# A change to a kernel

A Trainium2 kernel in Tile for eight cores. Each change is traced through the code before it is run; then its result is given, and at the end why.

## The inputs

From the reference program:

~~~python
kernel_name = 'mk_conv_seq_d2_conv_nhwc512_r4_9a4b52'
~~~

The reference program's inputs, by name, type and shape, before any split over the cores:

~~~text
x: bfloat16 [8, 56, 56, 128]
L0_conv_mlp_h1_w: bfloat16 [896, 448]
L0_conv_mlp_w1_w: bfloat16 [896, 448]
L0_conv_mlp_c_w: bfloat16 [128, 128]
L0_conv_reweight_h_w: bfloat16 [128, 128]
L0_conv_reweight_w_w: bfloat16 [128, 128]
L0_conv_param_h: bfloat16 [1, 448]
L0_conv_param_w: bfloat16 [1, 448]
L1_conv_wq: bfloat16 [128, 128]
L1_conv_bq: bfloat16 [128]
L1_conv_wk: bfloat16 [128, 128]
L1_conv_bk: bfloat16 [128]
L1_conv_wv: bfloat16 [128, 128]
L1_conv_bv: bfloat16 [128]
L1_conv_wo: bfloat16 [128, 128]
L1_conv_bo: bfloat16 [128]
L1_conv_ln_gamma: bfloat16 [128]
L1_conv_ln_beta: bfloat16 [128]
L1_conv_spatial_bias: bfloat16 [59, 59]
~~~

## The kernel

This version passes the check below. Lines that stand in the diff are not repeated here, as marked.

~~~python
import numpy as np
import ml_dtypes
import concourse.bass as bass
import concourse.tile as tile
from concourse import mybir
from contextlib import ExitStack
BF = mybir.dt.bfloat16
F16 = mybir.dt.float16
F32 = mybir.dt.float32
ACTF = mybir.ActivationFunctionType
ALU = mybir.AluOpType
PSUM = bass.MemoryType.PSUM
ENG = mybir.EngineType
H = 56
W = 56
C = 128
NG = 8
NF = 112
TOK = H * W
QC = 448
NCHUNK = TOK // QC
def input_shard_spec():
    return {"x": (("core_a", "core_b", "hbm"), None, None, None)}
def _constants():
    t = np.arange(448)
    ke = np.arange(226, 449, 2)
    ko = np.arange(225, 449, 2)
    cst = np.zeros((512, 4, NF), np.float64)
    for grp, ks in ((0, ke), (2, ko)):
        ang = 2 * np.pi * ((np.outer(t, ks)) % 896) / 896.0
        cst[:448, grp, :] = np.cos(ang)
        cst[:448, grp + 1, :] = -np.sin(ang)
    cst = cst.reshape(4, 128, 4, NF).transpose(1, 0, 2, 3)
    n = np.arange(448)
    dst = np.zeros((NF, 4, 448), np.float64)
    for grp, ks in ((0, ke), (2, ko)):
        ang = 2 * np.pi * ((np.outer(ks, 2 * n)) % 896) / 896.0
        wgt = np.where(ks == 448, 0.5, 1.0)[:, None]
        dst[:, grp, :] = -wgt * np.cos(ang)
        dst[:, grp + 1, :] = wgt * np.sin(ang)
    sel = np.zeros((128, 2, 56), np.float64)
    for hh in range(2):
        for w in range(56):
            sel[hh * 64 + w, hh, w] = 1.0
    b16 = ml_dtypes.bfloat16
    fold = np.concatenate([sel[:, 0] + sel[:, 1], sel[:, 0] - sel[:, 1]], axis=1)
    ident = np.concatenate([sel[:, 0], sel[:, 1]], axis=1)
    eye = np.eye(128)
# ... lines 49 to 55 stand in the diff
        small.astype(b16),
    )
NT = ((0, 128), (128, 96), (224, 128), (352, 96))
def kernel(tc, ins, outs):
    nc = tc.nc
    with ExitStack() as st:
        _body(tc, nc, ins, outs[0], st)
def _body(tc, nc, ins, out, st):
    cst_np, dst_np, small_np = _constants()
    cst_d = nc.inline_tensor(cst_np, name="dft_fwd")
    dst_d = nc.inline_tensor(dst_np, name="dft_inv")
    small_d = nc.inline_tensor(small_np, name="sel_small")
    x = ins["x"]
    xt = x.tensor if isinstance(x, bass.AP) else x
    x_off = x.offset if isinstance(x, bass.AP) else 0
    def xap(off, dims):
# ... lines 72 to 82 stand in the diff
    vH = keep.tile([128, 2, 8, 32], BF, name="vH")
    x1T = keep.tile([128, TOK], BF, name="x1T")
    x1k = keep.tile([128, TOK], BF, name="x1k")
    EA = keep.tile([128, 104, 88], BF, name="EA")
    EB = keep.tile([128, 104, 56], BF, name="EB")
    EH = keep.tile([128, 56, 56], BF, name="EH")
    woP = keep.tile([128, 2, 128], BF, name="woP")
    gam = keep.tile([112, 128], BF, name="gam")
    bet = keep.tile([112, 128], BF, name="bet")
# ... lines 92 to 100 stand in the diff
    l0w = pro.enter_context(tc.tile_pool(name="l0w", bufs=2))
    ps = pro.enter_context(tc.tile_pool(name="psp", bufs=8, space=PSUM))
# ... lines 103 to 115 stand in the diff
    sb = ins["L1_conv_spatial_bias"]
    nc.sync.dma_start(out=X[0][0:64], in_=xap(0, [[C, 64], [RS, 28], [1, C]]))
    nc.scalar.dma_start(out=X[0][64:120], in_=xap(28 * RS, [[C, 56], [RS, 28], [1, C]]))
    nc.gpsimd.dma_start(out=X[0][120:128], in_=xap(0, [[C, 8], [RS, 28], [1, C]]))
    nc.gpsimd.dma_start(out=small[:], in_=small_d[:, :])
    nc.sync.dma_start(
        out=frow[:, 0:59], in_=sb[:, 0:1].rearrange("a b -> b a"), allow_slow_non_contiguous=True
    )
    nc.sync.dma_start(out=X[1][0:56], in_=xap(0, [[RS, 56], [C, 28], [1, C]]))
    nc.scalar.dma_start(out=X[1][64:120], in_=xap(28 * C, [[RS, 56], [C, 28], [1, C]]))
    nc.gpsimd.dma_start(out=X[1][56:64], in_=xap(0, [[RS, 8], [C, 28], [1, C]]))
    nc.gpsimd.dma_start(out=X[1][120:128], in_=xap(0, [[RS, 8], [C, 28], [1, C]]))
    nc.scalar.dma_start(out=cst[:].rearrange("p a b c -> p (a b c)"), in_=cst_d[:, :])
    nc.gpsimd.dma_start(out=par[:, 0, :], in_=ins["L0_conv_param_h"][:, :])
    nc.gpsimd.dma_start(
        out=par[:, 1, :].rearrange("p (g h) -> p g h", g=8),
        in_=ins["L0_conv_param_w"][:, :].rearrange("p (h g) -> p g h", g=8),
        allow_slow_non_contiguous=True,
    )
# ... lines 135 to 175 stand in the diff
    nc.gpsimd.dma_start(out=bet[:], in_=ins["L1_conv_ln_beta"][:].partition_broadcast(112))
    nc.gpsimd.memset(ones[:], 1.0)
    nc.gpsimd.memset(neghalf[:], -0.5)
    nc.gpsimd.memset(wqk[:], 0.0)
    nc.gpsimd.memset(woP[:], 0.0)
    for g in range(2):
        for i in range(4):
            r0 = 64 * g + 16 * i
            nc.gpsimd.dma_start(
                out=woP[32 * i : 32 * i + 16, g, :], in_=ins["L1_conv_wo"][r0 : r0 + 16, :]
            )
    nc.gpsimd.memset(vA[:], 0.0)
    nc.gpsimd.memset(vH[:], 0.0)
    nc.gpsimd.memset(vA[:, :, :, 16:17], 1.0)
    nc.gpsimd.memset(vH[0:64, 0, :, 16:17], 1.0)
    nc.gpsimd.memset(vH[64:128, 1, :, 16:17], 1.0)
    flip = [0]
    def evac(o, i):
        flip[0] ^= 1
        if flip[0]:
            nc.vector.tensor_copy(o, i)
        else:
            nc.scalar.copy(o, i)
    Xg = [l0.tile([128, 8, 28 * 16], BF, name=f"Xg{b}") for b in range(2)]
    for b in range(2):
        for q in range(2):
            o = Xg[b][:, 4 * q : 4 * q + 4].rearrange("p g (j s) -> p g j s", s=16)
            i = X[b][:, :, 64 * q : 64 * q + 64].rearrange("p j (g s) -> p g j s", s=16)
            if q == 0:
                nc.vector.tensor_copy(o, i)
            else:
                nc.scalar.copy(o, i)
    tok = [None, None]
    U = [l0.tile([128, 4, 2, 448], F16, name=f"U{b}", tag=f"u{b}") for b in range(2)]
    rec = [l0.tile([128, 4, 512], BF, name=f"rec{b}") for b in range(2)]
    mlpT = [l0.tile([128, 4, 896], BF, name=f"mlpT{b}") for b in range(2)]
    hsb = [l0.tile([112, 4, 448], BF, name=f"hs{b}") for b in range(2)]
    abT = l0.tile([128, 2, 56], F32, name="abT")
    xT = l0.tile([128, TOK], BF, name="xT")
    thr = l0.tile([112, 2, 448], F32, name="thr")
    wT = l0.tile([128, 2, 128], BF, name="wT")
    wc = l0.tile([128, 128], F16, name="wc")
    for b in range(2):
        nc.gpsimd.memset(rec[b][:, :, 448:512], 0.0)
    def hview(ap, j):
        return ap.rearrange("p (hh j i w) -> p j i hh w", hh=2, j=7, i=4)[:, j]
    def wview(ap, j):
        return ap.rearrange("p (h ww j i) -> p j i ww h", ww=2, j=7, i=4)[:, j]
    def fold_in(b):
        for gh in range(2):
            for kt in range(4):
                rows_ = 128 if kt < 3 else 64
                p = bank()
                for gi in range(4):
                    nc.tensor.matmul(
                        p[:rows_, gi * 112 : gi * 112 + 112],
                        lhsT=Xg[b][:, 4 * gh + gi, 128 * kt : 128 * kt + rows_],
                        rhs=fold,
                        start=True,
                        stop=True,
                    )
                evac(
                    U[b][:rows_, kt].rearrange("p s (g w) -> p g s w", g=8)[:, 4 * gh : 4 * gh + 4],
                    p[:rows_, :448].rearrange("p (g s w) -> p g s w", g=4, s=2),
                )
    def thresholds():
        for b in range(2):
            p = bank()
            nc.tensor.matmul(p[:112, :448], lhsT=ones[:, 0:112], rhs=par[:, b, :], start=True, stop=True)
            nc.vector.tensor_scalar_max(thr[:, b, :], p[:112, :448], 0.0)
            nc.gpsimd.tensor_tensor(thr[:, b, :], thr[:, b, :], thr[:, b, :], op=ALU.mult)
    def small_weights():
        for i in range(2):
            p = bank(BF, (128, 128))
            nc.tensor.transpose(p[:], wsm[:, i, :], eye)
            evac(wT[:, i, :], p[:])
        p = bank()
# ... lines 253 to 278 stand in the diff
            for ob in range(7):
                nc.tensor.transpose(
                    p[:nn, ob * 128 : ob * 128 + 128], mlp[b][:, ob, n0 : n0 + nn], eye
                )
            evac(mlpT[b][:nn, nt, :], p[:nn, :])
    def x_transpose():
        for j in range(7):
            p = bank()
            for i in range(4):
                nc.tensor.matmul(
                    p[:, i * 112 : i * 112 + 112], lhsT=X[0][:, 4 * j + i, :], rhs=ident, start=True, stop=True
                )
            evac(hview(xT[:], j), p[:, :448].rearrange("p (i hh w) -> p i hh w", i=4, hh=2))
    def spectrum(b):
        hs = hsb[b]
        for par_i in range(2):
            pr = bank()
            pi = bank()
            for ri, pp in enumerate((pr, pi)):
                for kt in range(4):
                    rows_ = 128 if kt < 3 else 64
                    nc.tensor.matmul(
                        pp[:112, :448],
                        lhsT=cst[:rows_, kt, 2 * par_i + ri, :],
                        rhs=U[b][:rows_, kt, par_i, :],
                        start=kt == 0,
                        stop=kt == 3,
                    )
            s0 = l0w.tile([112, 448], F32, name="s0", tag="s0")
            s1 = l0w.tile([112, 448], F32, name="s1", tag="s1")
            nc.scalar.activation(s0[:], pr[:112, :448], ACTF.Square)
            nc.scalar.activation(s1[:], pi[:112, :448], ACTF.Square)
            nc.vector.tensor_add(s0[:], s0[:], s1[:])
            nc.vector.tensor_tensor(s1[:], s0[:], thr[:, b, :], op=ALU.is_lt)
            for ri, pp in enumerate((pr, pi)):
                nc.vector.scalar_tensor_tensor(
                    hs[:, 2 * par_i + ri, :], pp[:112, :448], 1.0 / 448.0, s1[:], op0=ALU.mult, op1=ALU.mult
                )
    def inverse(b):
        for nt, (n0, nn) in enumerate(NT):
            p = bank()
            for grp in range(4):
                nc.tensor.matmul(
                    p[:nn, :448],
                    lhsT=dst[:, grp, n0 : n0 + nn],
                    rhs=hsb[b][:, grp, :],
                    start=grp == 0,
                    stop=False,
                )
            hh = nt // 2
            t0 = 2 * (n0 - 224 * hh)
            for g in range(8):
                nc.tensor.matmul(
                    p[:nn, g * 56 : g * 56 + 56],
                    lhsT=Xg[b][:, g, t0 : t0 + 2 * nn : 2],
                    rhs=ident[:, hh * 56 : hh * 56 + 56],
                    start=False,
                    stop=g == 7,
                )
            evac(rec[b][:nn, nt, 0:448], p[:nn, :448])
    def mix(b):
        tok[b] = l0.tile([128, 28, C], BF, name=f"tok{b}", tag=f"mt{b}")
        for g in range(8):
            p = bank()
            for nt, (n0, nn) in enumerate(NT):
                for hh in range(2):
                    nc.tensor.matmul(
                        p[64 * hh : 64 * hh + 64, :448],
                        lhsT=rec[b][:nn, nt, 56 * g : 56 * g + 64],
                        rhs=mlpT[b][:nn, nt, 448 * hh : 448 * hh + 448],
                        start=nt == 0,
                        stop=nt == 3,
                    )
            evac(tok[b][:, :, 16 * g : 16 * g + 16], p[:, :448].rearrange("p (j s) -> p j s", s=16))
    def means(b):
        pm = bank()
        k = 0
        for src in (X[b], tok[b]):
            for j in range(28):
                nc.tensor.matmul(pm[:, :56], lhsT=src[:, j, :], rhs=fold[:, 0:56], start=k == 0, stop=k == 55)
                k += 1
        mT = l0w.tile([128, 56], BF, name="mT", tag="mT")
        nc.scalar.mul(mT[:], pm[:, :56], 1.0 / 56.0)
        pa = bank()
        nc.tensor.matmul(pa[:, :56], lhsT=wT[:, b, :], rhs=mT[:], start=True, stop=True)
        nc.scalar.copy(abT[:, b, :], pa[:, :56])
    def pre_sum(b, j, view):
        p = bank()
        nc.tensor.matmul(p[:, :448], lhsT=wc[:], rhs=view(xT[:], j), start=True, stop=False)
        for i in range(4):
            nc.tensor.matmul(
                p[:, i * 112 : i * 112 + 112], lhsT=tok[b][:, 4 * j + i, :], rhs=ident, start=False, stop=i == 3
            )
        return p[:, :448].rearrange("p (i hh w) -> p i hh w", i=4, hh=2)
    fold_in(0)
    thresholds()
    fold_in(1)
    spectrum(0)
    mlp_transpose(0)
    spectrum(1)
    small_weights()
    inverse(0)
    x_transpose()
    mix(0)
    mlp_transpose(1)
    inverse(1)
    means(0)
    A = l0.tile([128, TOK], BF, name="A", tag="u0")
    tB = l0.tile([128, TOK], BF, name="tB", tag="u1")
    for j in range(7):
        nc.scalar.copy(hview(A[:], j), pre_sum(0, j, hview))
    mix(1)
    for j in range(7):
        src = pre_sum(1, j, wview)
        sc = abT[:, 0, :].rearrange("p (ww j i) -> p j i ww", ww=2, j=7)[:, j].unsqueeze(3).to_broadcast([128, 4, 2, 56])
        nc.vector.tensor_tensor(wview(tB[:], j), src, sc, op=ALU.mult)
    means(1)
    for j in range(7):
        sl = slice(j * QC, j * QC + QC)
        av = A[:, sl].rearrange("p (h w) -> p h w", h=8)
        nc.gpsimd.tensor_tensor(
            av, av, abT[:, 1, 8 * j : 8 * j + 8].unsqueeze(2).to_broadcast([128, 8, 56]), op=ALU.mult
        )
        nc.vector.tensor_add(x1T[:, sl], A[:, sl], tB[:, sl])
        xv = x1T[:, sl].rearrange("p (a w) -> p a w", a=8)
        nc.vector.tensor_copy(
            x1k[:, 384 * j : 384 * j + 384].rearrange("p (t a b) -> p a t b", t=3, a=8),
            xv[:, :, 0:48].rearrange("p a (t b) -> p a t b", t=3)[:, :, :, ::-1],
        )
        nc.scalar.copy(
            x1k[:, 2688 + 64 * j : 2752 + 64 * j].rearrange("p (a b) -> p a b", a=8), xv[:, :, 48:56][:, :, ::-1]
        )
    def make_k(pb, j, g):
        sl = slice(j * QC, j * QC + QC)
        p = pb()
# ... lines 414 to 427 stand in the diff
            kt = t0 + i
            nc.tensor.matmul(
                p[:, i * 128 : i * 128 + 128],
                lhsT=x1k[:, 128 * kt : 128 * kt + 128],
                rhs=wqkv[:, 2, :],
                start=True,
                stop=True,
            )
        nc.vector.tensor_tensor(
            vA[:, t0 : t0 + 4, :, 0:16],
            p[:, :512].rearrange("p (t h d) -> p t h d", t=4, h=8),
            bvb[:].rearrange("p (h d) -> p h d", h=8).unsqueeze(1).to_broadcast([128, 4, 8, 16]),
            op=ALU.add,
        )
    def make_vh(pb):
        p = pb()
        for i in range(2):
            nc.tensor.matmul(
                p[64 * i : 64 * i + 64, 0:128], lhsT=x1k[:, 3072:3136], rhs=wqkv[:, 2, :], start=True, stop=True
            )
        for i in range(2):
            nc.vector.tensor_tensor(
                vH[64 * i : 64 * i + 64, i, :, 0:16],
                p[64 * i : 64 * i + 64, 0:128].rearrange("p (h d) -> p h d", h=8),
                bvb[64 * i : 64 * i + 64].rearrange("p (h d) -> p h d", h=8),
                op=ALU.add,
            )
    make_q(bank, 0, 0)
    make_k(bank, 0, 0)
    make_k(bank, 1, 0)
# ... lines 458 to 467 stand in the diff
    for c in range(NCHUNK):
        units += [(c, 0, kt, i) for kt in range(24) for i in range(4)]
        units += [(c, 2, 24, i) for i in range(4)]
        units += [(c, 1, kt, i) for kt in range(24) for i in range(4)]
    steps = [units[n : n + 3] for n in range(0, len(units), 3)]
    po_of = {}
    ctx_of = {}
    pm_of = {}
    jobs = []
    def window(kt, c):
        if kt < 21:
            hb, wc_ = kt // 3, kt % 3
            dh = 8 * c - 8 * hb + 48
            dw = 32 - 16 * wc_
            return EA[:, dh : dh + 8, dw : dw + 56]
        dh = 8 * c - 16 * (kt - 21) + 48
        return EB[:, dh : dh + 8, :]
    def front(n):
        grp = steps[n]
        nu = len(grp)
        sp = pS.tile([128, 3, 512], F32, name="sp", tag="sp")
        pr = wk.tile([128, 3, QC], BF, name="pr", tag="pr")
        pm = wk.tile([128, 3, QC], BF, name="pm", tag="pm", bufs=5)
        for u, (c, g, kt, i) in enumerate(grp):
            q0 = c * QC
            if g < 2:
                nc.tensor.matmul(
                    sp[:, u, :QC],
                    lhsT=kT[g][32 * i : 32 * i + 32, 128 * kt : 128 * kt + 128],
                    rhs=qT[g][32 * i : 32 * i + 32, q0 : q0 + QC],
                    start=True,
                    stop=True,
                )
            else:
                for gg in range(2):
                    for hf in range(2):
                        nc.tensor.matmul(
                            sp[64 * hf : 64 * hf + 64, u, 224 * gg : 224 * gg + 224],
                            lhsT=kT[gg][32 * i : 32 * i + 32, 3072:3136],
                            rhs=qT[gg][32 * i : 32 * i + 32, q0 + 224 * hf : q0 + 224 * hf + 224],
                            start=True,
                            stop=True,
                        )
        nc.scalar.activation(pr[:, :nu, :], sp[:, :nu, :QC], ACTF.Exp, scale=0.25)
        u = 0
        while u < nu:
            v = u
            while v < nu and grp[v][:3] == grp[u][:3]:
                v += 1
            c, g, kt, _ = grp[u]
            if g < 2:
                nc.vector.tensor_tensor(
                    pm[:, u:v, :].rearrange("p u (r w) -> p u r w", r=8),
                    pr[:, u:v, :].rearrange("p u (r w) -> p u r w", r=8),
                    window(kt, c).unsqueeze(1).to_broadcast([128, v - u, 8, 56]),
                    op=ALU.mult,
                )
            else:
                nc.vector.tensor_tensor(
                    pm[:, u:v, :].rearrange("p u (x r w) -> p (u x) r w", x=2, r=4),
                    pr[:, u:v, :].rearrange("p u (x r w) -> p (u x) r w", x=2, r=4),
                    EH[:, 8 * c : 8 * c + 4, :].unsqueeze(1).to_broadcast([128, 2 * (v - u), 4, 56]),
                    op=ALU.mult,
                )
            u = v
        pm_of[n] = pm
    def po_tile(c, g):
        if (c, g) not in po_of:
            po_of[(c, g)] = pO.tile([128, 512], F32, name="po", tag=f"po{g}")
        return po_of[(c, g)]
    def back(n):
        pm = pm_of.pop(n)
        for u, (c, g, kt, i) in enumerate(steps[n]):
            if g < 2:
                nc.tensor.matmul(
                    po_tile(c, g)[32 * i : 32 * i + 32, :QC],
                    lhsT=vA[:, kt, 4 * g + i, :],
                    rhs=pm[:, u, :],
                    start=g == 0 and kt == 0,
                    stop=g == 1 and kt == 23,
# ... lines 548 to 554 stand in the diff
                        nc.tensor.matmul(
                            po_tile(c, gg)[32 * i : 32 * i + 32, 224 * hf : 224 * hf + 224],
                            lhsT=vH[:, hf, 4 * gg + i, :],
                            rhs=pm[:, u, 224 * gg : 224 * gg + 224],
                            start=gg == 1 and hf == 0,
                            stop=gg == 0 and hf == 1,
# ... lines 561 to 584 stand in the diff
                lhsT=rc[:, 4 * t : 4 * t + 4].rearrange("p i d -> p (i d)"),
                rhs=eye[:112, :112],
                start=True,
# ... lines 588 to 636 stand in the diff
            y[:],
# ... lines 638 to 657 stand in the diff
            if j < 6:
                items.append(lambda j=j: make_v(pb, 4 * j))
        items.append(lambda: make_vh(pb))
        items.append(lambda: make_q(pb, 0, 1))
        for j in (6, 0, 1, 2, 3, 4, 5):
            items.append(lambda j=j: make_k(pb, j, 1))
# ... lines 664 to 669 stand in the diff
            active.append([0, jobs.pop(0)])
        for e in list(active):
            if e[0] > 0:
                e[0] -= 1
                if e[0] > 0:
                    continue
            try:
                e[0] = next(e[1])
# ... lines 678 to 683 stand in the diff
            if n < len(steps):
                front(n)
            if n >= LAG:
                back(n - LAG)
# ... lines 688 to 690 stand in the diff
~~~

## The check

Each version is built for the chip and then run in the instruction-level simulator with its race detector on. The run must end, and the outputs must be finite and agree with the reference within bounds. A version can fail by a data race, a semaphore race, a deadlock, NaN or inf, wrong values, a read of memory that it has not written, or a refusal by the build. The simulator fills memory that was never written with NaN and refuses most reads of bytes that still belong to an earlier tile. Tile gives a tile its slot at its first write; tiles of one tag take their slots in the order in which the code first writes them, while other ready work may be reordered; a deadlock over slots is found when the kernel is built.

## Change 1, to the kernel above

~~~diff
--- before.py
+++ after.py
@@ -49,7 +49,10 @@
     s4 = np.zeros((128, 4))
     for i in range(4):
         s4[32 * i + 16, i] = 1.0
-    small = np.concatenate([fold, ident, eye, s4], axis=1)
+    hsel = np.zeros((128, 32))
+    for i in range(4):
+        hsel[32 * i : 32 * i + 16, i] = 1.0
+    small = np.concatenate([fold, ident, eye, s4, hsel], axis=1)
     return (
         np.ascontiguousarray(cst.reshape(128, -1)).astype(np.float16),
         dst.reshape(NF, -1).astype(np.float16),
@@ -72,11 +75,12 @@
         return bass.AP(xt, x_off + off, dims)
     keep = st.enter_context(tc.tile_pool(name="keep", bufs=1))
     RS = W * C
-    small = keep.tile([128, 356], BF, name="small")
+    small = keep.tile([128, 388], BF, name="small")
     fold = small[:, 0:112]
     ident = small[:, 112:224]
     eye = small[:, 224:352]
     s4 = small[:, 352:356]
+    hsel = small[:, 356:388]
     qT = [keep.tile([128, TOK], BF, name=f"qT{g}") for g in range(2)]
     kT = [keep.tile([128, TOK], BF, name=f"kT{g}") for g in range(2)]
     vA = keep.tile([128, 24, 8, 32], BF, name="vA")
@@ -92,9 +96,13 @@
     bvb = keep.tile([128, 128], BF, name="bvb")
     rows = keep.tile([1, 128], BF, name="rows")
     ones = keep.tile([1, 448], BF, name="ones")
+    frow = keep.tile([1, 128], BF, name="frow")
+    lim = keep.tile([1, 2], F32, name="lim")
+    nmax = keep.tile([128, 8], F32, name="nmax")
+    flag = keep.tile([128, 1], mybir.dt.int32, name="flag")
     wqk = keep.tile([128, 2, 2, 4, 32], BF, name="wqk")
     wqkv = keep.tile([128, 3, 128], BF, name="wqkv")
-    bcol = keep.tile([128, 2, 2], F32, name="bcol")
+    bcol = keep.tile([128, 2], F32, name="bcol")
     neghalf = keep.tile([112, 4], F32, name="neghalf")
     pro = ExitStack()
     l0 = pro.enter_context(tc.tile_pool(name="l0", bufs=1))
@@ -103,13 +111,12 @@
     def bank(dt=F32, shape=(128, 512)):
         return ps.tile(list(shape), dt, name="bank", tag="bank")
     X = [l0.tile([128, 28, C], BF, name=f"X{b}") for b in range(2)]
-    frow = l0.tile([1, 128], BF, name="frow")
     par = l0.tile([1, 2, 448], BF, name="par")
     cst = l0.tile([128, 4, 4, NF], F16, name="cst")
     dst = l0.tile([NF, 4, 448], F16, name="dst")
     mlp = [l0.tile([128, 7, 448], BF, name=f"mlp{b}", tag=f"mt{b}") for b in range(2)]
     wsm = l0.tile([128, 3, 128], BF, name="wsm")
-    brow = l0.tile([1, 2, 128], BF, name="brow")
+    brow = l0.tile([1, 128], BF, name="brow")
     mlp_names = ("L0_conv_mlp_h1_w", "L0_conv_mlp_w1_w")
     def mlp_load(eng, b):
         eng.dma_start(out=mlp[b][:], in_=ins[mlp_names[b]][:, :].rearrange("(a p) i -> p a i", p=128))
@@ -135,41 +142,46 @@
     mlp_load(nc.scalar, 0)
     nc.scalar.dma_start(out=dst[:].rearrange("p a b -> p (a b)"), in_=dst_d[:, :])
     mlp_load(nc.scalar, 1)
+    def build_tables(row, tag, pool):
+        fe_d = nc.dram_tensor(f"fe_{tag}", [128], BF)
+        f2_d = nc.dram_tensor(f"f2_{tag}", [127, 112], BF)
+        nc.sync.dma_start(out=fe_d[:].unsqueeze(0), in_=row[:])
+        f2 = pool.tile([64, 112], BF, name="f2")
+        nc.sync.dma_start(out=f2[:, 55:112], in_=bass.AP(fe_d, 0, [[1, 64], [1, 57]]))
+        nc.vector.tensor_copy(f2[:, 0:55], f2[:, 110:55:-1])
+        nc.sync.dma_start(out=bass.AP(f2_d, 63 * 112, [[112, 64], [1, 112]]), in_=f2[:])
+        nc.sync.dma_start(
+            out=bass.AP(f2_d, 62 * 112, [[56, 2], [-112, 63], [1, 56]]),
+            in_=bass.AP(f2_d, 64 * 112, [[56, 2], [112, 63], [1, 56]]),
+        )
+        def f2ap(x0, y0, dims):
+            return bass.AP(f2_d, (63 + x0) * 112 + 55 + y0, dims)
+        for a in range(8):
+            nc.sync.dma_start(
+                out=EA[16 * a : 16 * a + 16], in_=f2ap(-48 - a, -47, [[1, 16], [112, 104], [1, 88]])
+            )
+        for a in range(16):
+            nc.sync.dma_start(
+                out=EB[8 * a : 8 * a + 8], in_=f2ap(-48 - a, -55, [[1, 8], [112, 104], [1, 56]])
+            )
+        for a in range(16):
+            off = -48 - a if a < 8 else -44 - (a - 8)
+            nc.sync.dma_start(
+                out=EH[8 * a : 8 * a + 8], in_=f2ap(off, -55, [[1, 8], [112, 56], [1, 56]])
+            )
     fe = l0.tile([1, 128], BF, name="fe")
     nc.vector.tensor_copy(frow[:, 59:128], frow[:, 58:59].to_broadcast([1, 69]))
     nc.scalar.activation(fe[:], frow[:], ACTF.Exp)
-    fe_d = nc.dram_tensor("fe_scratch", [128], BF)
-    f2_d = nc.dram_tensor("f2_scratch", [127, 112], BF)
-    nc.sync.dma_start(out=fe_d[:].unsqueeze(0), in_=fe[:])
-    f2 = l0.tile([64, 112], BF, name="f2")
-    nc.sync.dma_start(out=f2[:, 55:112], in_=bass.AP(fe_d, 0, [[1, 64], [1, 57]]))
-    nc.vector.tensor_copy(f2[:, 0:55], f2[:, 110:55:-1])
-    nc.sync.dma_start(out=bass.AP(f2_d, 63 * 112, [[112, 64], [1, 112]]), in_=f2[:])
-    nc.sync.dma_start(
-        out=bass.AP(f2_d, 62 * 112, [[56, 2], [-112, 63], [1, 56]]),
-        in_=bass.AP(f2_d, 64 * 112, [[56, 2], [112, 63], [1, 56]]),
-    )
-    def f2ap(x0, y0, dims):
-        return bass.AP(f2_d, (63 + x0) * 112 + 55 + y0, dims)
-    for a in range(8):
-        nc.sync.dma_start(
-            out=EA[16 * a : 16 * a + 16], in_=f2ap(-48 - a, -47, [[1, 16], [112, 104], [1, 88]])
-        )
-    for a in range(16):
-        nc.sync.dma_start(
-            out=EB[8 * a : 8 * a + 8], in_=f2ap(-48 - a, -55, [[1, 8], [112, 104], [1, 56]])
-        )
-    for a in range(16):
-        off = -48 - a if a < 8 else -44 - (a - 8)
-        nc.sync.dma_start(
-            out=EH[8 * a : 8 * a + 8], in_=f2ap(off, -55, [[1, 8], [112, 56], [1, 56]])
-        )
+    nc.vector.tensor_reduce(lim[:, 0:1], frow[:], axis=mybir.AxisListType.X, op=ALU.max, apply_absolute_value=True)
+    nc.vector.tensor_scalar(lim[:, 0:1], lim[:, 0:1], -3.9, 3.9 * 75.0, op0=ALU.mult, op1=ALU.add)
+    nc.vector.tensor_scalar_max(lim[:, 0:1], lim[:, 0:1], 0.0)
+    nc.vector.tensor_tensor(lim[:, 1:2], lim[:, 0:1], lim[:, 0:1], op=ALU.mult)
+    build_tables(fe, "exp", l0)
     for i, nm in enumerate(("L0_conv_reweight_h_w", "L0_conv_reweight_w_w", "L0_conv_mlp_c_w")):
         nc.gpsimd.dma_start(out=wsm[:, i, :], in_=ins[nm][:, :])
     for i, nm in enumerate(("L1_conv_wq", "L1_conv_wk", "L1_conv_wv")):
         nc.gpsimd.dma_start(out=wqkv[:, i, :], in_=ins[nm][:, :])
-    for i, nm in enumerate(("L1_conv_bq", "L1_conv_bk")):
-        nc.gpsimd.dma_start(out=brow[:, i, :], in_=ins[nm][:].unsqueeze(0))
+    nc.gpsimd.dma_start(out=brow[:], in_=ins["L1_conv_bq"][:].unsqueeze(0))
     nc.gpsimd.dma_start(out=rows[:], in_=ins["L1_conv_bo"][:].unsqueeze(0))
     nc.gpsimd.dma_start(out=bvb[:], in_=ins["L1_conv_bv"][:].partition_broadcast(128))
     nc.gpsimd.dma_start(out=gam[:], in_=ins["L1_conv_ln_gamma"][:].partition_broadcast(112))
@@ -253,26 +265,23 @@
         nc.tensor.matmul(p[:, :128], lhsT=wsm[:, 2, :], rhs=eye, start=True, stop=False)
         nc.tensor.matmul(p[:, :128], lhsT=eye, rhs=eye, start=False, stop=True)
         evac(wc[:], p[:, :128])
-        brp = l0.tile([1, 2, 2, 4, 32], BF, name="brp")
+        brp = l0.tile([1, 2, 4, 32], BF, name="brp")
         nc.gpsimd.memset(brp[:], 0.0)
+        nc.gpsimd.tensor_copy(brp[:, :, :, 0:16], brow[:].rearrange("p (g i d) -> p g i d", g=2, i=4))
         for i in range(2):
             nc.gpsimd.tensor_copy(
                 wqk[:, i, :, :, 0:16], wqkv[:, i, :].rearrange("p (g i d) -> p g i d", g=2, i=4)
             )
-            nc.gpsimd.tensor_copy(
-                brp[:, i, :, :, 0:16], brow[:, i, :].rearrange("p (g i d) -> p g i d", g=2, i=4)
-            )
         p = bank()
-        for i in range(2):
-            for g in range(2):
-                nc.tensor.matmul(
-                    p[:, 2 * i + g : 2 * i + g + 1],
-                    lhsT=brp[:, i, g].rearrange("p i d -> p (i d)"),
-                    rhs=ones[:, 0:1],
-                    start=True,
-                    stop=True,
-                )
-        nc.vector.tensor_copy(bcol[:].rearrange("p a b -> p (a b)"), p[:, 0:4])
+        for g in range(2):
+            nc.tensor.matmul(
+                p[:, g : g + 1],
+                lhsT=brp[:, g].rearrange("p i d -> p (i d)"),
+                rhs=ones[:, 0:1],
+                start=True,
+                stop=True,
+            )
+        nc.vector.tensor_copy(bcol[:], p[:, 0:2])
     def mlp_transpose(b):
         for nt, (n0, nn) in enumerate(NT):
             p = bank(BF, (128, 896))
@@ -414,14 +423,14 @@
         nc.tensor.matmul(
             p[:, :448], lhsT=wqk[:, 1, g].rearrange("p i d -> p (i d)"), rhs=x1k[:, sl], start=True, stop=True
         )
-        nc.vector.tensor_scalar_add(kT[g][:, sl], p[:, :448], bcol[:, 1, g : g + 1])
+        nc.vector.tensor_copy(kT[g][:, sl], p[:, :448])
     def make_q(pb, j, g):
         sl = slice(j * QC, j * QC + QC)
         p = pb()
         nc.tensor.matmul(
             p[:, :448], lhsT=wqk[:, 0, g].rearrange("p i d -> p (i d)"), rhs=x1T[:, sl], start=True, stop=True
         )
-        nc.vector.tensor_scalar_add(qT[g][:, sl], p[:, :448], bcol[:, 0, g : g + 1])
+        nc.vector.tensor_scalar_add(qT[g][:, sl], p[:, :448], bcol[:, g : g + 1])
     def make_v(pb, t0):
         p = pb()
         for i in range(4):
@@ -458,10 +467,11 @@
     make_v(bank, 0)
     make_v(bank, 4)
     pro.close()
-    wk = st.enter_context(tc.tile_pool(name="wk", bufs=4, reuse_waits="tile"))
-    wk1 = st.enter_context(tc.tile_pool(name="wk1", bufs=2, reuse_waits="tile"))
-    pS = st.enter_context(tc.tile_pool(name="pS", bufs=2, space=PSUM, reuse_waits="tile"))
-    pO = st.enter_context(tc.tile_pool(name="pO", bufs=1, space=PSUM, reuse_waits="tile"))
+    att = ExitStack()
+    wk = att.enter_context(tc.tile_pool(name="wk", bufs=4, reuse_waits="tile"))
+    wk1 = att.enter_context(tc.tile_pool(name="wk1", bufs=2, reuse_waits="tile"))
+    pS = att.enter_context(tc.tile_pool(name="pS", bufs=2, space=PSUM, reuse_waits="tile"))
+    pO = att.enter_context(tc.tile_pool(name="pO", bufs=1, space=PSUM, reuse_waits="tile"))
     def spare(g):
         return lambda: pO.tile([128, 512], F32, name="pmisc", tag=f"po{g}")
     units = []
@@ -548,7 +558,7 @@
                     skip_group_check=True,
                 )
                 if g == 1 and kt == 23 and i == 3:
-                    jobs.append(finish(c, 1))
+                    start_finish(c, 1)
             else:
                 for gg in range(2):
                     for hf in range(2):
@@ -561,24 +571,33 @@
                             skip_group_check=True,
                         )
                 if i == 3:
-                    jobs.append(finish(c, 0))
-    def finish(c, g):
-        po = po_of.pop((c, g))
-        cr = wk1.tile([128, QC], BF, name="cr", tag="cr")
+                    start_finish(c, 0)
+    def gather_out(c, stage, pool):
+        every = pool.tile([128, 8, 512], BF, name="every", tag="every")
+        with tc.collective(replica_groups=[list(range(8))], shared_outs=[every[:]], sems=1) as cc:
+            (recv,) = cc.sems
+            inc = cc.remote_dma_broadcast_einops(every[:], stage, remote_sem=recv, repeat="R p f -> S p R f")
+            cc.wait_inc(recv, inc, acquire=[every[:]])
+        nc.sync.dma_start(
+            out=bass.AP(out.tensor if isinstance(out, bass.AP) else out, c * QC * C, [[512, 112], [TOK * C, 8], [1, 512]]),
+            in_=every[:112],
+        )
+    def finish(c, g, po, pool, spare, xs, after, gather_out):
+        cr = pool.tile([128, QC], BF, name="cr", tag="cr")
         nc.vector.tensor_copy(cr[:], po[:, :QC])
         yield 2
-        pd = spare(g)()
+        pd = spare()
         for t in range(4):
             nc.tensor.matmul(
                 pd[:112, 4 * t : 4 * t + 4], lhsT=cr[:, 112 * t : 112 * t + 112], rhs=s4, start=True, stop=True
             )
-        rf = wk1.tile([112, 16], F32, name="rf", tag="rf")
+        rf = pool.tile([112, 16], F32, name="rf", tag="rf")
         nc.vector.reciprocal(rf[:], pd[:112, :16])
         yield 1
-        rc = wk1.tile([112, 16, 32], BF, name="rc", tag="rc")
+        rc = pool.tile([112, 16, 32], BF, name="rc", tag="rc")
         nc.vector.tensor_copy(rc[:], rf[:].unsqueeze(2).to_broadcast([112, 16, 32]))
         yield 2
-        pb = spare(g)()
+        pb = spare()
         for t in range(4):
             nc.tensor.matmul(
                 pb[:, 112 * t : 112 * t + 112],
@@ -588,49 +607,45 @@
                 stop=True,
             )
         yield 1
-        cn = wk1.tile([128, QC], BF, name="cn", tag=f"cn{g}")
+        cn = pool.tile([128, QC], BF, name="cn", tag=f"cn{g}")
         nc.vector.tensor_tensor(cn[:], cr[:], pb[:, :QC], op=ALU.mult)
         ctx_of[(c, g)] = cn
         if g == 0:
             yield 1
-            if c + 1 < NCHUNK:
-                make_q(spare(0), c + 1, 0)
-                yield 2
-                make_q(spare(0), c + 1, 1)
+            yield from after()
             return
         yield 2
-        q0 = c * QC
-        pj = spare(1)()
+        pj = spare()
         for t in range(4):
             o = pj[:112, 128 * t : 128 * t + 128]
             for gg in range(2):
                 nc.tensor.matmul(
                     o, lhsT=ctx_of[(c, gg)][:, t:QC:4], rhs=woP[:, gg, :], start=gg == 0, stop=False
                 )
-            nc.tensor.matmul(o, lhsT=x1T[:, q0 + t : q0 + QC : 4], rhs=eye, start=False, stop=False)
+            nc.tensor.matmul(o, lhsT=xs[:, t:QC:4], rhs=eye, start=False, stop=False)
             nc.tensor.matmul(o, lhsT=ones[:, 0:112], rhs=rows[:], start=False, stop=True)
             yield 1
-        rs = wk1.tile([112, 4, 128], F32, name="rs", tag="rs")
+        rs = pool.tile([112, 4, 128], F32, name="rs", tag="rs")
         nc.vector.tensor_copy(rs[:].rearrange("p t c -> p (t c)"), pj[:112, :])
         yield 1
-        stt = wk1.tile([112, 4, 6], F32, name="stt", tag="stt")
-        mv = wk1.tile([112, 4, 2], F32, name="mv", tag="mv")
+        stt = pool.tile([112, 4, 6], F32, name="stt", tag="stt")
+        mv = pool.tile([112, 4, 2], F32, name="mv", tag="mv")
         for t in range(4):
             nc.vector.bn_stats(stt[:, t, :], rs[:, t, :])
             nc.vector.bn_aggr(mv[:, t, :], stt[:, t, :])
             yield 1
-        rstd = wk1.tile([112, 4], F32, name="rstd", tag="rstd")
+        rstd = pool.tile([112, 4], F32, name="rstd", tag="rstd")
         nc.gpsimd.tensor_scalar(rstd[:], mv[:, :, 1], 1e-5, None, op0=ALU.add)
         nc.gpsimd.tensor_tensor(rstd[:], rstd[:], neghalf[:], op=ALU.pow)
         yield 2
-        y = wk1.tile([112, 4, 128], F32, name="y", tag="y")
+        y = pool.tile([112, 4, 128], F32, name="y", tag="y")
         for t in range(4):
             nc.vector.tensor_scalar(
                 y[:, t, :], rs[:, t, :], mv[:, t, 0:1], rstd[:, t : t + 1], op0=ALU.subtract, op1=ALU.mult
             )
             yield 1
         nc.gpsimd.tensor_tensor(y[:], y[:], gam[:].unsqueeze(1).to_broadcast([112, 4, 128]), op=ALU.mult)
-        stage = wk1.tile([128, 512], BF, name="stage", tag="stage")
+        stage = pool.tile([128, 512], BF, name="stage", tag="stage")
         nc.gpsimd.memset(stage[96:128, :], 0.0)
         nc.gpsimd.tensor_tensor(
             stage[:112].rearrange("p (t c) -> p t c", t=4),
@@ -638,20 +653,73 @@
             bet[:].unsqueeze(1).to_broadcast([112, 4, 128]),
             op=ALU.add,
         )
-        every = wk1.tile([128, 8, 512], BF, name="every", tag="every")
-        with tc.collective(replica_groups=[list(range(8))], shared_outs=[every[:]], sems=1) as cc:
+        gather_out(c, stage[:])
+    def norms(j, pb):
+        sl = slice(j * QC, j * QC + QC)
+        tiles = (qT[0], qT[1], kT[0], kT[1])
+        sq = wk1.tile([128, 4, QC], BF, name="sq", tag="sq", bufs=1)
+        for t, src in enumerate(tiles):
+            nc.gpsimd.tensor_tensor(sq[:, t, :], src[:, sl], src[:, sl], op=ALU.mult)
+        yield 5
+        p = pb()
+        for t in range(4):
+            nc.tensor.matmul(p[32 * t : 32 * t + 32, :QC], lhsT=hsel, rhs=sq[:, t, :], start=True, stop=True)
+        nc.vector.tensor_reduce(nmax[:, j : j + 1], p[:, :QC], axis=mybir.AxisListType.X, op=ALU.max)
+        yield 1
+    def raise_flag():
+        nm = wk1.tile([128, 1], BF, name="nm", bufs=1)
+        nc.vector.tensor_reduce(nm[:], nmax[:, 0:7], axis=mybir.AxisListType.X, op=ALU.max)
+        yield 1
+        p = spare(0)()
+        nc.tensor.matmul(p[0:1, 0:128], lhsT=nm[:], rhs=eye, start=True, stop=True)
+        row = wk1.tile([1, 128], F32, name="row", bufs=1)
+        nc.vector.tensor_copy(row[:], p[0:1, 0:128])
+        yield 1
+        top = wk1.tile([1, 2], F32, name="top", bufs=1)
+        fl1 = wk1.tile([1, 8], BF, name="fl1", bufs=1)
+        nc.vector.tensor_tensor(row[:, 0:64], row[:, 0:64], row[:, 64:128], op=ALU.mult)
+        nc.vector.tensor_reduce(top[:, 0:1], row[:, 0:64], axis=mybir.AxisListType.X, op=ALU.max)
+        nc.vector.tensor_tensor(top[:, 1:2], top[:, 0:1], lim[:, 1:2], op=ALU.is_lt)
+        nc.vector.tensor_scalar(
+            fl1[:], top[:, 1:2].to_broadcast([1, 8]), -1.0, 1.0, op0=ALU.mult, op1=ALU.add
+        )
+        yield 2
+        p = spare(0)()
+        nc.tensor.matmul(p[:, 0:8], lhsT=ones[:, 0:128], rhs=fl1[:], start=True, stop=True)
+        fl = wk1.tile([128, 8], BF, name="fl", bufs=1)
+        nc.vector.tensor_copy(fl[:], p[:, 0:8])
+        yield 2
+        fla = wk1.tile([128, 8, 8], BF, name="fla", bufs=1)
+        with tc.collective(replica_groups=[list(range(8))], shared_outs=[fla[:]], sems=1) as cc:
             (recv,) = cc.sems
-            inc = cc.remote_dma_broadcast_einops(every[:], stage[:], remote_sem=recv, repeat="R p f -> S p R f")
-            cc.wait_inc(recv, inc, acquire=[every[:]])
-        nc.sync.dma_start(
-            out=bass.AP(out.tensor if isinstance(out, bass.AP) else out, c * QC * C, [[512, 112], [TOK * C, 8], [1, 512]]),
-            in_=every[:112],
+            inc = cc.remote_dma_broadcast_einops(fla[:], fl[:], remote_sem=recv, repeat="R p f -> S p R f")
+            cc.wait_inc(recv, inc, acquire=[fla[:]])
+        fl2 = wk1.tile([128, 8], F32, name="fl2", bufs=1)
+        nc.gpsimd.tensor_copy(fl2[:], fla[:, :, 0])
+        for w in (4, 2, 1):
+            nc.gpsimd.tensor_tensor(fl2[:, 0:w], fl2[:, 0:w], fl2[:, w : 2 * w], op=ALU.add)
+        nc.gpsimd.tensor_copy(flag[:], fl2[:, 0:1])
+    def after_half(c):
+        def run():
+            if c + 1 < NCHUNK:
+                make_q(spare(0), c + 1, 0)
+                yield 2
+                make_q(spare(0), c + 1, 1)
+                yield 2
+                yield from norms(c + 1, spare(0))
+                if c + 2 == NCHUNK:
+                    yield from raise_flag()
+        return run
+    def start_finish(c, g):
+        q0 = c * QC
+        jobs.append(
+            finish(
+                c, g, po_of.pop((c, g)), wk1, spare(g), x1T[:, q0 : q0 + QC], after_half(c),
+                lambda c, stage: gather_out(c, stage, wk1),
+            )
         )
     def produce():
         pb = spare(1)
-        items = []
-        for j in range(2, 7):
-            items += [lambda j=j: make_k(pb, j, 0), lambda j=j: make_v(pb, 4 * (j - 0) if j < 6 else -1)]
         items = []
         for j in range(2, 7):
             items.append(lambda j=j: make_k(pb, j, 0))
@@ -664,6 +732,7 @@
         for it in items:
             it()
             yield 1
+        yield from norms(0, pb)
     active = []
     def tick():
         while jobs:
@@ -678,6 +747,116 @@
             except StopIteration:
                 active.remove(e)
     LAG = 3
+    def guarded():
+        with ExitStack() as es:
+            gp = es.enter_context(tc.tile_pool(name="gp", bufs=1))
+            gw = es.enter_context(tc.tile_pool(name="gw", bufs=2))
+            gS = es.enter_context(tc.tile_pool(name="gS", bufs=4, space=PSUM))
+            gO = es.enter_context(tc.tile_pool(name="gO", bufs=1, space=PSUM))
+            f4 = gp.tile([1, 128], BF, name="f4")
+            nc.vector.tensor_scalar(f4[:], frow[:], 4.0, None, op0=ALU.mult)
+            build_tables(f4, "raw", gp)
+            stages = gp.tile([128, NCHUNK, 512], BF, name="stages")
+            with tc.For_i(0, NCHUNK, 1) as c:
+                cols = bass.ds(c * QC, QC)
+                drow = bass.ds(c * 8, 56)
+                qc = [gp.tile([128, QC], BF, name=f"qc{g}") for g in range(2)]
+                xc = gp.tile([128, QC], BF, name="xc")
+                ta = gp.tile([128, 56, 88], BF, name="ta")
+                tb = gp.tile([128, 56, 56], BF, name="tb")
+                th = gp.tile([64, 8, 56], BF, name="th")
+                for g in range(2):
+                    nc.vector.tensor_copy(qc[g][:], qT[g][:, cols])
+                nc.vector.tensor_copy(xc[:], x1T[:, cols])
+                nc.vector.tensor_copy(ta[:], EA[:, drow, :])
+                nc.vector.tensor_copy(tb[:], EB[:, drow, :])
+                nc.vector.tensor_copy(th[:], EH[0:64, bass.ds(c * 8, 8), :])
+                def biases(kt):
+                    if kt < 21:
+                        dh, dw = 48 - 8 * (kt // 3), 32 - 16 * (kt % 3)
+                        return ta[:, dh : dh + 8, dw : dw + 56]
+                    if kt < 24:
+                        dh = 48 - 16 * (kt - 21)
+                        return tb[:, dh : dh + 8, :]
+                    return th[:]
+                def scores(g, i, kt, shift=None):
+                    r = 128 if kt < 24 else 64
+                    p = gS.tile([128, 512], F32, name="gs", tag="gs")
+                    nc.tensor.matmul(
+                        p[:r, :QC],
+                        lhsT=kT[g][32 * i : 32 * i + 32, 128 * kt : 128 * kt + r],
+                        rhs=qc[g][32 * i : 32 * i + 32, :],
+                        start=True,
+                        stop=False,
+                    )
+                    nc.tensor.matmul(p[:r, :QC], lhsT=eye[:r, :r], rhs=biases(kt), start=False, stop=shift is None)
+                    if shift is not None:
+                        nc.tensor.matmul(p[:r, :QC], lhsT=ones[:, 0:r], rhs=shift, start=False, stop=True)
+                    return r, p
+                def misc():
+                    return gO.tile([128, 512], F32, name="gm", tag="gm")
+                for g in range(2):
+                    po = gO.tile([128, 512], F32, name="gpo", tag=f"gpo{g}")
+                    for i in range(4):
+                        top = gw.tile([128, QC], F32, name="top", tag="top")
+                        for kt in range(25):
+                            r, p = scores(g, i, kt)
+                            if kt == 0:
+                                nc.vector.tensor_copy(top[:], p[:, :QC])
+                            else:
+                                nc.vector.tensor_tensor(top[:r], top[:r], p[:r, :QC], op=ALU.max)
+                        tob = gw.tile([128, QC], BF, name="tob", tag="tob")
+                        nc.vector.tensor_copy(tob[:], top[:])
+                        pm_ = misc()
+                        for t in range(4):
+                            nc.tensor.matmul(
+                                pm_[:112, 128 * t : 128 * t + 128],
+                                lhsT=tob[:, 112 * t : 112 * t + 112],
+                                rhs=eye,
+                                start=True,
+                                stop=True,
+                            )
+                        m4 = gw.tile([112, 4], BF, name="m4", tag="m4")
+                        nc.vector.tensor_reduce(
+                            m4[:],
+                            pm_[:112, :].rearrange("p (t k) -> p t k", t=4),
+                            axis=mybir.AxisListType.X,
+                            op=ALU.max,
+                        )
+                        nc.vector.tensor_scalar(m4[:], m4[:], -1.0, None, op0=ALU.mult)
+                        pn = misc()
+                        for t in range(4):
+                            nc.tensor.matmul(
+                                pn[0:1, 112 * t : 112 * t + 112],
+                                lhsT=m4[:, t : t + 1],
+                                rhs=eye[:112, :112],
+                                start=True,
+                                stop=True,
+                            )
+                        shift = gw.tile([1, QC], BF, name="shift", tag="shift")
+                        nc.vector.tensor_copy(shift[:], pn[0:1, :QC])
+                        for kt in range(25):
+                            r, p = scores(g, i, kt, shift[:])
+                            pe = gw.tile([128, QC], BF, name="pe", tag="pe")
+                            nc.scalar.activation(pe[:r], p[:r, :QC], ACTF.Exp, scale=0.25)
+                            vv = vA[:, kt, 4 * g + i, :] if kt < 24 else vH[0:64, 0, 4 * g + i, :]
+                            nc.tensor.matmul(
+                                po[32 * i : 32 * i + 32, :QC],
+                                lhsT=vv,
+                                rhs=pe[:r],
+                                start=kt == 0,
+                                stop=kt == 24,
+                                skip_group_check=True,
+                            )
+                    for _ in finish(
+                        0, g, po, gw, misc, xc, lambda: (),
+                        lambda _, stage: nc.vector.tensor_copy(
+                            stages[:, bass.ds(c, 1), :], stage.unsqueeze(1)
+                        ),
+                    ):
+                        pass
+            for c in range(NCHUNK):
+                gather_out(c, stages[:, c, :], gw)
     jobs.append(produce())
     with tc.manual_schedule(engines={ENG.PE, ENG.Activation, ENG.DVE}):
         for n in range(len(steps) + LAG):
@@ -688,3 +867,7 @@
             tick()
         while active:
             tick()
+    att.close()
+    unsafe = nc.values_load(flag[0:1, 0:1], min_val=0, max_val=8)
+    with tc.If(unsafe > 0):
+        guarded()
~~~

### Trace

1. Hunks in order.
 - `small` grows from 356 to 388 columns; `hsel` is columns 356:388.
 - `frow` moves to `keep`. `lim`, `nmax` and `flag` are new. `bcol` becomes `[128, 2]`, and `brow` and `brp` lose their K half.
 - `build_tables` wraps the bias tables (`fe_d`, `f2_d`, `f2`, EA, EB, EH).
 - `make_k` copies without bias; `make_q` uses `bcol[:, g : g + 1]`.
 - The attention pools move under `att`.
 - `finish` takes its pool, spare, x slice, follow-up and gather as arguments.
 - `norms`, `raise_flag`, `after_half` and `start_finish` are added, with new uses of po0, po1 and `wk1`, and one new collective.
 - `guarded` is added behind `tc.If(unsafe > 0)`.

2. Constants. `fold` is 112 wide, `ident` 112, `eye` 128, `s4` 4 and `hsel` 32, which sum to 388. The tile has 388 columns and the load takes `small_d[:, :]` whole. All of `hsel` is therefore written before its first read.

3. Is dropping the K bias legal in value? A score is q·(k + bk) = q·k + q·bk. The second term is the same for every key of one query, so softmax cancels it. The query bias stays through `brp[:, :, :, 0:16]`, whose source is `brow[:]` viewed as 1,2,4,16. Two matmuls fill `p[:, 0:2]` and the copy reads exactly `p[:, 0:2]`. No reader of `bcol[:, 1, ...]` is left in the printed lines. This closes.

4. Prologue space. `keep` gains 64 for `small`, 256 for `frow`, 8 for `lim`, 32 for `nmax` and 4 for `flag`, and loses 8 on `bcol`. `l0` loses 256 for `frow`, 256 for `brow` and 512 for `brp`. The prologue sum falls, so no new shortage arises. The attention phase gains `sq` at 4*448*2 = 3584 bytes and small tiles, in a phase that no longer holds `l0`.

5. Limit. `frow[:, 59:128]` is filled before the reduction, and 0:59 comes from the DMA. `lim[:, 0:1]` becomes 3.9*(75 - max|f|), clipped at 0, and `lim[:, 1:2]` its square. The chain is in place on one partition, with the waits left to Tile. Is `lim` released with `l0`? It is in `keep`, as is `frow`, which `guarded` reads later.

6. `build_tables(fe, "exp", l0)` issues the same DMAs as the removed block, in the same order. DRAM names are `fe_exp` and `f2_exp`, then `fe_raw` and `f2_raw`, so they do not clash.

7. `norms`. GpSimd writes `sq[:, t, :]` from SBUF, so no PSUM operand reaches it. Four matmuls write `p[32 * t : 32 * t + 32, :QC]` with K = 128 and M = 32. Each is a `start=True` group in one bank; does one clear another's bits? The Trainium skill's PSUM page says the cleared region is bank × written quadrants, so the four groups are independent. All 128 rows are written before the reduce over `p[:, :QC]`. Columns 4 to 31 of `hsel` are zero, so those rows hold zero, not NaN.

8. Slot po1 on the first trip. `produce` runs 18 items: 5 `make_k`, 4 `make_v`, `make_vh`, `make_q` and 7 `make_k`. At one per tick they take ticks 0 to 17. `norms(0, pb)` squares at about tick 18 and writes `p` at about 23. When does the accumulator of po1 first get written? At the units `(0, 2, 24, i)`, numbers 96 to 99, in step 32, whose `back` is at n = 35. The spare tile is written and drained before that, so po1's order is spare then accumulator, without a cycle.

9. Slot po0 on a middle trip. `finish(c, 0)` starts after unit 99 of the chunk. Its yields 2, 1, 2, 1, 1 put `make_q` near tick 7, the second near 9, the squares near 11 and the norm tile near 16. Chunk c+1's first po0 write is at unit 196, about 32 steps after the start. The order holds with about 15 ticks to spare.

10. Last trip of that kind, c = 5. `norms(6)` ends near 17; `raise_flag` takes po0 near 18 and 21 and copies out, ending near 23, still below 32. With c = 6 `after_half` yields nothing. Columns of `nmax`: 0 from `produce`, 1 to 6 from c = 0 to 5, so `nmax[:, 0:7]` is fully written. Column 7 is never read. `norms(6)` needs K chunk 6 of both groups, which the produce items make long before.

11. Flag arithmetic. The transpose puts 128 maxima in row 0; entries 0:64 are q for both groups and 64:128 are k in matching order. The product compares with `lim[:, 1:2]`. `fl1` becomes 0 when safe. The broadcast matmul uses `ones[:, 0:128]` with K = 1. All matmul operands are bf16, and the DVE pairs both start on partition 0.

12. New collective. `fla` is `[128, 8, 8]` and `fl` is `[128, 8]`, matching "R p f -> S p R f" as 512 columns do in `gather_out`. It has its own semaphore through `sems=1`. Could the GpSimd wait close a cycle between cores? The data that each core sends come only from its own work, and the program is the same on all eight. The sum over eight flags is equal on every core, so all cores take the same branch.

13. `finish` by name. In `start_finish` the argument `spare(g)` is the function, and `spare()` calls it. `xs[:, t:QC:4]` on `x1T[:, q0 : q0 + QC]` equals the old `q0 + t : q0 + QC : 4`. `gather_out(c, stage[:])` reaches the lambda with `wk1`. `stage` rows 96:128 are zeroed first and 96:112 overwritten, as before.

14. After attention. `att.close()` precedes `nc.values_load(flag[0:1, 0:1], ...)`; `flag` sits in `keep`, int32, written by GpSimd. Its ordering is a tracked access.

15. `guarded` indices. `drow` spans c*8 to c*8+56, at c = 6 ending at 104, the size of EA and EB. Inside, `dh` runs 48 to 0 and ends at 56. EH ends at 56. `kt = 24` uses 64 rows from 3072 to 3136, `vH[0:64, 0]` and EH rows 0:64, whose offset is -48-a. Raw biases are scaled by 4 and the exponential by 0.25, which agree. The shift is constant per query. PSUM takes 4 + 3 = 7 banks. Each quadrant of `po` is one group of 25 matmuls.

16. Its finish. `lambda: ()` makes `yield from` legal, and `ctx_of[(0, 0)]` precedes `(0, 1)`. The copy into `stages[:, bass.ds(c, 1), :]` has shape 128,1,512. The later Python loop rebinds `c` only after the dynamic loop is traced. SBUF is light: `ta` 9856, `tb` 6272, `stages` 7168 and `every` 16384 bytes beside `keep` once `wk` is closed.

17. What remains open is whether the builder takes a collective inside an `If`, and a register-held slice in these operands; the Trainium skill does not say. No printed line fails.

18. Weighing. The riskiest new access is the norm tile sharing po0 and po1 with the accumulators; the tick counts in steps 8 to 10 (23 before 35, 23 before 32) close it. Values are unchanged when the flag stays 0, and the fallback computes the same softmax. The forecast is a pass, with a builder refusal in the conditional block as the main residue.

Verdict before the run: it passes the check (chance of passing: 71 in 100).

### Result

The version passed the check.

## Why change 1 passed

A near version deadlocked:

~~~text
concourse.bass_interp.DeadlockException: Deadlock detected!
Tile stage_4125 (needed by I-4126, InstMemset from kernel.py::649) is waiting for a slot of tag 'stage' (without tag= or offset=, a tile's tag is its name) of pool 'wk1' (bufs=2); all of that tag's slots are held by stage_2377, stage_3251.
Tile sq_1803 (needed by I-1806, InstTensorTensor from kernel.py::662) is waiting for a slot of tag 'sq' (without tag= or offset=, a tile's tag is its name) of pool 'wk1' (bufs=1); all of that tag's slots are held by sq_1410.
Tile pmisc_1483 (needed by I-1484, InstMatmult from kernel.py::666) is waiting for a slot of tag 'po0' of pool 'pO' (bufs=1); all of that tag's slots are held by po_1177.
[cut]
~~~

From that version to this one:

~~~diff
--- before.py
+++ after.py
@@ -655,5 +655,5 @@
         )
         gather_out(c, stage[:])
-    def norms(j):
+    def norms(j, pb):
         sl = slice(j * QC, j * QC + QC)
         tiles = (qT[0], qT[1], kT[0], kT[1])
@@ -661,6 +661,6 @@
         for t, src in enumerate(tiles):
             nc.gpsimd.tensor_tensor(sq[:, t, :], src[:, sl], src[:, sl], op=ALU.mult)
-        yield 6
-        p = spare(0)()
+        yield 5
+        p = pb()
         for t in range(4):
             nc.tensor.matmul(p[32 * t : 32 * t + 32, :QC], lhsT=hsel, rhs=sq[:, t, :], start=True, stop=True)
@@ -707,5 +707,5 @@
                 make_q(spare(0), c + 1, 1)
                 yield 2
-                yield from norms(c + 1)
+                yield from norms(c + 1, spare(0))
                 if c + 2 == NCHUNK:
                     yield from raise_flag()
@@ -733,5 +733,5 @@
             it()
             yield 1
-        yield from norms(0)
+        yield from norms(0, pb)
     active = []
     def tick():
~~~

The easiest break was the first norm tile. In `produce`, `pb = spare(1)` and `yield from norms(0, pb)` take it from tag `po1`. Of the 18 items, item 0 runs at tick 0 and item 17 at tick 17; the squares follow at tick 18 and the norm matmuls, after `yield 5`, at tick 23. The `po1` accumulator is first written by unit 96, in step 32, so at n = 35. The slot is free in between.

The near version took `p = spare(0)()` inside `norms`, at tick 24. The `po0` accumulator opens in `back(0)` at n = 3 and gets its last matmuls from unit 99, in step 33, at n = 36. Its slot was therefore held. The message says so: `pmisc_1483` waits for `po0`, held by `po_1177`. PE is under `tc.manual_schedule`, so the matmuls that would finish `po_1177` are behind the waiting one. The `sq` and `stage` waits are likely its consequences.

Later calls may keep `spare(0)`: they run after `finish(c, 0)` has emptied `po0`, with the norm tile 16 ticks in and the next `po0` write about 32 steps in. The rule, a one-slot tag is not granted while its holder is unfinished, comes from the message and `bufs=1`.

On a chip. No chip run of this version is shown, and a pass in the simulator leaves that open.

The trace in hindsight. The forecast was right. Step 8 decided it, with 23 before 35 for `po1`; steps 9 and 10 cover the later `po0` tiles. Step 8 has one false phrase: "numbers 96 to 99, in step 32". Step 32 holds units 96 to 98 and unit 99 is in step 33; the first write at n = 35 stands. The other recounted numbers hold, among them 7, 9, 11 and 16 in step 9 and the 7 banks in step 15. The pass settles step 17's doubt that the build might refuse the collective or register-held slices in the `If`. Whether the arm executed is not shown, so its values stay not run. No step rested on left-out lines.

To carry over. When a new job borrows a one-slot PSUM tag from an accumulator under a manual schedule, count the ticks at which it asks against the steps at which that accumulator opens and is read out, separately for the first chunk and the later ones.
